# A change to a kernel

A Trainium2 kernel in raw Bass. Each change is traced through the code before it is run; then its result is given, and at the end why.

## The inputs

From the reference program:

~~~python
kernel_name = 'mk_macaron_d1_jaxref_r8_ac6f80'
~~~

The reference program's inputs, by name, type and shape:

~~~text
L0_attn_qkv: float32 [4, 1024, 128]
L0_attn_Wq: float32 [128, 128]
L0_attn_bq: float32 [128]
L0_attn_Wk: float32 [128, 32]
L0_attn_bk: float32 [32]
L0_attn_Wv: float32 [128, 32]
L0_attn_bv: float32 [32]
L0_attn_Wo: float32 [128, 128]
L0_attn_bo: float32 [128]
L0_attn_slopes: float32 [16]
L0_ffn_gate_w: float32 [8, 128]
L0_ffn_lb_bias: float32 [8]
L0_ffn_expert_gate_w: float32 [8, 64, 128]
L0_ffn_expert_up_w: float32 [8, 64, 128]
L0_ffn_expert_down_w: float32 [8, 128, 64]
L0_ffn_shared_gate_w: float32 [128, 128]
L0_ffn_shared_up_w: float32 [128, 128]
L0_ffn_shared_down_w: float32 [128, 128]
~~~

## The kernel

This version passes the check below. Parts that the changes do not touch are left out, as marked.

~~~python
from collections import namedtuple
from contextlib import ExitStack
import concourse.bass as bass
from concourse import mybir
F32 = mybir.dt.float32
BF16 = mybir.dt.bfloat16
ALU = mybir.AluOpType
ACT = mybir.ActivationFunctionType
AX = mybir.AxisListType
P = 128
BATCH, SEQ, DM = 4, 1024, 128
TILES = BATCH * SEQ // P
GT = 4
GN = GT * P
GROUPS = TILES // GT
HEADS, KVH, DH = 16, 4, 8
HPG = HEADS // KVH
UNITS = BATCH * KVH
EXPERTS, INTER = 8, 64
HT = (EXPERTS * INTER + 2 * INTER) // P
MT = EXPERTS * INTER // P
EPS = 1e-5
LOWEST = -3e38
QSCALE = float(DH) ** -0.5
BIAS_ROWS = 9
RUNS = [(0, 3), (1, 2), (2, 1)]
PARTS = sum(n for _, n in RUNS)
PRODS = DH * PARTS
K1 = BIAS_ROWS + PRODS
K2 = K1 + 2
RG = 64
SLOTS = 2
assert K2 <= RG and HPG == 2 * SLOTS
LOADS = 6
STORES = 2 * len(RUNS)
HEAD_ORDER = (0, 2, 1, 3)
HALF = 512
QT = HALF // P
STEPS = [(j, kt) for j in range(2) for kt in range(QT * (j + 1))]
NSTEP = len(STEPS)
NEXP = NSTEP * SLOTS
# ... lines 42 to 53 left out
PIECES = pass1_pieces()
NP1 = len(PIECES)
FIRST_HALF = sum(t < QT for t, *_ in PIECES)
SECOND_STACK = PIECES.index((0, 0, 4, 0, P, True))
PER_STEP = [4, 3, 2, 2, 4, 4, 4, 4, 4, 4, 2, 1]
assert sum(PER_STEP) == NP1 and len(PER_STEP) == NSTEP and NP1 % 2 == 0
STEP_START = [sum(PER_STEP[:s]) for s in range(NSTEP)]
RING, SBANK, OBANK = 3, 3, 7
START_ITEMS = NP1 + 1
UNIT_ITEMS = NP1 + 4
BO_PARTS = 8
EARLY = [range(0, 3), range(3, 9), range(9, 10)]
START_T = HPG + 10
W1_STEP = 0
EV1_STEP = 1
EV0_STEP = QT + 1
OT1_STEP = 3
OT0_STEP = 8
W0_STEP = 5
FFN_SEMS = ("ve", "rs", "xn", "T", "xT", "xA", "gl", "lg", "sig", "sel", "mT", "mk", "G", "U", "sg", "h", "tot", "tops",
            "wds", "Y", "yT", "T2", "x", "ch_up", "ch_down", "ve2", "rs2", "xn2", "Tb", "xTb", "Q", "K", "V", "qf", "k0",
            "kf", "pq", "pk", "ch_k", "v", "dw0", "dw1", "out")
FfnSems = namedtuple("FfnSems", FFN_SEMS)
def after(eng, sem, value):
    if not isinstance(value, int) or value > 0:
        eng.wait_ge(sem, value)
class Chain:
    def __init__(self, eng, sem):
        self.eng, self.sem = eng, sem
        self.base, self.n = 0, 0
    def at(self, base):
        self.base, self.n = base, 0
    def link(self, ins):
        self.n += 1
        ins.then_inc(self.sem, 1)
        self.eng.wait_ge(self.sem, self.base + self.n)
class Ring:
    def __init__(self):
        self.base, self.bank0, self.n = 0, 0, 0
    def unit(self, i, first):
        before = START_ITEMS if first else START_ITEMS - 1 + UNIT_ITEMS * i
        self.base, self.n = before, 0
        self.bank0 = (START_ITEMS if first else START_ITEMS - 1) % RING
    def take(self):
        at = self.bank0 + self.n, self.base + self.n
        self.n += 1
        return at[0] % RING, at[1]
assert UNIT_ITEMS % RING == 0
def over_groups(eng, body):
    body(0, 0, True, False)
    body(1, 1, False, False)
    body(2, 0, False, False)
    with eng.Fori(1, (GROUPS - 2) // 2) as r:
        body(2 * r + 1, 1, False, False)
        body(2 * r + 2, 0, False, False)
    body(GROUPS - 1, 1, False, True)
def over_units(body):
    for i in range(UNITS):
        body(i, i % 2, i == 0, i == UNITS - 1)
def macaron(nc, dram, out):
    ctx = ExitStack()
    with ctx:
        def sb(name, shape, dt=F32):
            return ctx.enter_context(nc.sbuf_tensor(name, shape, dt))
        def sem(name):
            return ctx.enter_context(nc.semaphore(name))
        ps = ctx.enter_context(nc.psum_tensor("ps", [P, 8, 512], F32))
        q_scr = nc.dram_tensor("q_scr", [BATCH, HEADS * DH, PARTS, SEQ], BF16, kind="Internal").ap()
        k_scr = nc.dram_tensor("k_scr", [BATCH, KVH * DH, PARTS, SEQ], BF16, kind="Internal").ap()
        bias_scr = nc.dram_tensor("bias_scr", [HEADS, BIAS_ROWS, SEQ], BF16, kind="Internal").ap()
# ... lines 124 to 130 left out
        ident_b = cb[:, 0, :]
# ... lines 132 to 153 left out
        h_all = sb("h_all", [P, GROUPS, HT, GN])
# ... lines 155 to 158 left out
        idle = sb("idle", [P, 4 + HPG])
# ... lines 160 to 175 left out
        v_all = sb("v_all", [P, UNITS, SEQ // P, DH])
        xnT_all = sb("xnT_all", [P, GROUPS, GN])
        qs = xnT_all[:, 0:GROUPS // 2, :].rearrange("p c n -> p (c n)").bitcast(BF16)\
            .rearrange("p (a h n) -> p a h n", a=2, h=SLOTS)
        ks = sb("ks", [P, 2, SEQ], BF16)
        vb = sb("vb", [P, 2, SEQ // P, 32])
        mx = sb("mx", [P, 2, 2, QT, HPG])
        mm_ = sb("mm_", [P, QT, HPG])
        wb = sb("wb", [P, QT, 2, 2, SLOTS], BF16)
        wt = sb("wt", [2 * HPG, 2, HALF], BF16)
        osb = sb("osb", [P, 2, HALF])
        krows = osb[0:RG + BIAS_ROWS].rearrange("p a n -> p (a n)")
        rden = sb("rden", [P, QT * HPG])
        attn = sb("attn", [P, UNITS, SEQ // P, HPG * DH])
        pr = h_all[:, 0:3, 0:HPG, :]
        masked = h_all[:, 3, 0:HPG // 2, :].rearrange("p a n -> p (a n)").bitcast(BF16)\
            .rearrange("p (a n) -> p a n", n=HALF)
        SW = TILES * EXPERTS
        choice = h_all[:, GROUPS - 1, 0:MT, :].rearrange("p a n -> p (a n)")
# ... lines 195 to 217 left out
        def ffn_sems(n):
            return FfnSems(*[sem(f"f{n}_{name}") for name in FFN_SEMS])
# ... lines 220 to 222 left out
        a_in = sem("a_in")
        a_out = sem("a_out")
        a_w = sem("a_w")
        a_wc = sem("a_wc")
        a_wd = [sem("a_wd_first"), sem("a_wd_second")]
        a_sc = sem("a_sc")
        a_ex = sem("a_ex")
        a_pv = sem("a_pv")
        a_ov = sem("a_ov")
        a_on = sem("a_on")
# ... lines 233 to 235 left out
        def xt(c):
            return x[:, bass.ds(c * GT, GT), :]
        def bank(b):
            return ps[:, b, :]
        @block.sync
        def _(sp):
            xd = dram["x"].rearrange("(c t p) f -> c p t f", t=GT, p=P)
            def load(names, s):
                for dst, name in names:
                    sp.dma_start(dst[tuple(slice(None) for _ in dst.shape)], dram[name]).then_inc(s, 16)
# ... lines 246 to 259 left out
            def store_parts(c, b, half):
                sp.wait_ge(f1.pq, c + 1)
                sp.wait_ge(f1.pk, c + 1)
                par = half
                n = slice(half * GN, half * GN + GN)
                dw = f1.dw1 if half else f1.dw0
                r = 0
                for part, products in RUNS:
                    sp.dma_start(q_scr[b, :, r:r + products, n],
                                 qp[:, par, part, None, :].broadcast_to([P, products, GN])).then_inc(dw, 16)
                    sp.dma_start(k_scr[b, :, r:r + products, n], kp[:, par, 0:products]).then_inc(dw, 16)
                    r += products
            def load_stack(i, par, g, half):
                s = a_ld[half][par]
                n = slice(half * HALF, half * HALF + HALF)
                for r in range(2):
                    at, h0 = RG * r, SLOTS * r
                    sp.dma_start(qs[at:at + BIAS_ROWS, par, :, n],
                                 bias_scr[HPG * g + h0:HPG * g + h0 + SLOTS, :, n].rearrange("h r n -> r h n"))\
                        .then_inc(s, 16)
                    sp.dma_start(ks[at + BIAS_ROWS:at + K1, par, n], k_units[i, :, n]).then_inc(s, 16)
                    sp.dma_start(qs[at + BIAS_ROWS:at + K1, par, :, n],
                                 q_units[i, h0:h0 + SLOTS, :, n].rearrange("h m n -> m h n")).then_inc(s, 16)
            def load_maxima(i, par, j):
                sp.wait_ge(a_wc, 2 * i + j + 1)
                for r in range(2):
                    sp.dma_start(qs[RG * r + K1:RG * r + K2, par, :, HALF * j:HALF * j + HALF],
                                 wt[HPG * r:HPG * r + HPG, j, :]).then_inc(a_wd[j], 16)
            store_parts(0, 0, 0)
            store_parts(1, 0, 1)
            sp.wait_ge(f1.dw0, 16 * STORES)
# ... lines 291 to 300 left out
            sp.wait_ge(f1.dw0, 16 * STORES * BATCH)
            sp.wait_ge(f1.dw1, 16 * STORES * BATCH)
            def reload(i, g):
                sp.wait_ge(a_pv, NSTEP * (i - 2) + 2 * QT)
                load_stack(i, g % 2, g, 0)
                sp.wait_ge(a_pv, NSTEP * (i - 1))
                load_stack(i, g % 2, g, 1)
            def unit_loads(i, par, first, last):
                load_maxima(i, par, 1)
                if not last:
                    load_maxima(i + 1, 1 - par, 0)
                if i + 2 < UNITS:
                    reload(i + 2, (i + 2) % KVH)
# ... lines 314 to 329 left out
            def clear_keys():
                pool.wait_ge(s_init, 2)
                pool.memset(ks[:, :, :], 1.0).then_inc(s_kz, 1)
                pool.wait_ge(s_kz, 1)
            def rsqrt(c, par, ve_sem, xn_sem, rs_sem):
                pool.wait_ge(ve_sem, c + 1)
                after(pool, xn_sem, c - 1)
                pool.tensor_tensor(rstd[:, par, :], ve[:, par, :], mhalf[:, :], ALU.pow).then_inc(rs_sem, 1)
                pool.wait_ge(rs_sem, c + 1)
            def split(c, par):
                pool.wait_ge(f1.k0, c + 1)
                pool.tensor_tensor(kres, kf[0:KVH * DH, :], kp[:, par, 0, :], ALU.subtract)
                pool.tensor_tensor(kp[:, par, 1, :], kf[0:KVH * DH, :], kp[:, par, 0, :], ALU.subtract).then_inc(f1.ch_k, 1)
                pool.wait_ge(f1.ch_k, c + 1)
                pool.tensor_tensor(kp[:, par, 2, :], kres, kp[:, par, 1, :], ALU.subtract).then_inc(f1.pk, 1)
                pool.wait_ge(f1.pk, c + 1)
            def down_body(c, par, first, last):
                rsqrt(c, par, f1.ve2, f1.xn2, f1.rs2)
                if not first:
                    split(c - 1, 1 - par)
# ... lines 350 to 357 left out
            def add_bo(n):
                w = TILES // BO_PARTS
                t = slice(n * w, n * w + w)
                pool.tensor_tensor(x[:, t, :], x[:, t, :], bo[:, None, :].broadcast_to([P, w, P]), ALU.add)\
                    .then_inc(o_bo, 1)
            def load_v(i, par):
                after(pool, a_pv, NSTEP * (i - 1))
                pool.tensor_copy(vb[:, par, :, 0:DH], v_all[:, i, :, :]).then_inc(a_vb, 1)
            def values_and_bo(i, par, first, last):
                if not last:
                    load_v(i + 1, 1 - par)
                if i < BO_PARTS:
                    add_bo(i)
# ... lines 371 to 376 left out
        def _(act):
# ... lines 378 to 392 left out
                def silu(k, b):
                    act.wait_ge(f.G, k + 1)
                    after(act, f.h, k - 1)
                    act.activation(sg[:, b, :], bank(3 + b), ACT.Silu).then_inc(f.sg, 1)
# ... lines 397 to 403 left out
                def mask_T(c, par):
                    act.wait_ge(f.mT, c + 1)
                    after(act, f.G, 0 if isinstance(c, int) and c < 2 else GROUPS + MT * (c - 1))
                    act.activation(maskT[:, par, :], ps[0:EXPERTS, 2, 0:GN // 2].bitcast(BF16), copy)\
                       .then_inc(f.mk, 1)
                def routed_tiles(c, par, first, last):
                    for n in range(MT):
                        silu(GROUPS + MT * c + n, n % 2)
                        if n == 2 and not last:
                            mask_T(c + 1, 1 - par)
# ... lines 414 to 420 left out
                def y_T(c, par):
                    act.wait_ge(f.Y, c + 1)
                    after(act, f.T2, c - 1)
                    act.activation(yT[:, par, :], bank(par), copy).then_inc(f.yT, 1)
                def xn_T(c, par):
                    act.wait_ge(f.Tb, c + 1)
                    after(act, f.K, c - 1)
                    act.activation(xnT[:, par, :], bank(4), copy).then_inc(f.xTb, 1)
# ... lines 429 to 442 left out
                def body(c, par, first, last):
                    if qkv and not first:
                        xn_T(c - 1, 1 - par)
                    if not last:
                        y_T(c + 1, 1 - par)
                    if qkv and not first:
                        qk(c - 1, 1 - par)
# ... lines 450 to 454 left out
            def out_evac(i, j):
                act.wait_ge(a_pv, NSTEP * i + (QT if j == 0 else NSTEP))
                after(act, a_on, 2 * i + j - 1)
                act.activation(osb[:, j, :], bank(OBANK), copy).then_inc(a_ov, 1)
            def attention():
                def body(i, par, first, last):
                    for s, (j, kt) in enumerate(STEPS):
                        lo = max(0, kt - QT * j) * P
                        after(act, a_pv, NSTEP * i + s - 2)
                        for p in range(SLOTS):
                            m = SLOTS * s + p
                            act.wait_ge(a_sc, NEXP * i + m + 1)
                            b = SBANK + 2 * p
                            act.activation(pr[:, s % 3, p:HPG:SLOTS, lo:HALF], ps[:, b:b + 2, lo:HALF], ACT.Exp)\
                               .then_inc(a_ex, 1)
                            if p == 0 and s == EV1_STEP and not first:
                                out_evac(i - 1, 1)
                            if p == 0 and s == EV0_STEP:
                                out_evac(i, 0)
                over_units(body)
                out_evac(UNITS - 1, 1)
            def out_proj():
                def body(c, par, first, last):
                    act.wait_ge(o_T, c + 1)
                    after(act, o_y, c - 1)
                    act.activation(yT[:, par, :], bank(par), copy).then_inc(o_aT, 1)
                over_groups(act, body)
# ... lines 482 to 489 left out
        def _(dve):
            V = ALU
# ... lines 492 to 530 left out
            def ln_apply(c, par, s_rs, s_T, s_xn):
                after(dve, s_T, c)
                dve.wait_ge(s_rs, c + 1)
                for t in range(GT):
                    ins = dve.tensor_scalar(xn[:, t, :], x[:, c * GT + t, :], mv[:, par, t, 0:1],
                                            rstd[:, par, t:t + 1], V.subtract, V.mult)
                ins.then_inc(s_xn, 1)
            def ffn_up(f, load_sem):
                ch = Chain(dve, f.ch_up)
                LN_LINKS, TOP_LINKS = 2, 18
                def hidden(k, b, c, tile):
                    dve.wait_ge(f.U, k + 1)
                    dve.wait_ge(f.sg, k + 1)
                    dve.tensor_tensor(h_all[:, c, tile, :], bank(5 + b), sg[:, b, :], V.mult).then_inc(f.h, 1)
# ... lines 545 to 564 left out
                def wide(a):
                    return a[:, :, None].broadcast_to([P, TILES, EXPERTS])
# ... lines 567 to 581 left out
                def mask(c, par):
                    after(dve, f.mT, c - 1)
                    dve.tensor_copy(unsel_g[:, par, :, :], unsel[:, bass.ds(c * GT, GT), :]).then_inc(f.sel, 1)
# ... lines 585 to 632 left out
            def ffn_down(f, qkv):
                ch = Chain(dve, f.ch_down)
                LN_LINKS, SPLIT_LINKS = 2, 2
                LINKS = LN_LINKS + SPLIT_LINKS
                def split(c, par):
                    dve.wait_ge(f.qf, c + 1)
                    ch.link(dve.tensor_tensor(qres, qf[:, :], qp[:, par, 0, :], V.subtract))
                    ch.link(dve.tensor_copy(qp[:, par, 1, :], qres))
                    dve.tensor_tensor(qp[:, par, 2, :], qres, qp[:, par, 1, :], V.subtract).then_inc(f.pq, 1)
                def values(c, b, half):
                    dve.wait_ge(f.V, c + 1)
                    vin = bank(7).rearrange("p (t w) -> p t w", t=GT)[:, :, KVH * DH:2 * KVH * DH]\
                        .rearrange("p t (g d) -> p g t d", g=KVH)
                    dve.tensor_copy(v_all[:, bass.ds(KVH * b, KVH), GT * half:GT * half + GT, :], vin)\
                       .then_inc(f.v, 1)
                def body(c, par, first, last, batch=None):
                    if batch is not None:
                        values(c - 2, batch, par)
                    dve.wait_ge(f.T2, c + 1)
                    dve.tensor_tensor(xt(c), xt(c), bank(2 + par).rearrange("p (t f) -> p t f", t=GT), V.add)\
                       .then_inc(f.x, 1)
                    if qkv:
                        ch.at(0 if first else LINKS * c - SPLIT_LINKS)
                        dve.wait_ge(f.x, c + 1)
                        ln_stats(c, par, ch, f.ve2)
                        ln_apply(c, par, f.rs2, f.Tb, f.xn2)
                        if last:
                            for n in EARLY[0]:
                                reduce(n)
                        if not first:
                            split(c - 1, 1 - par)
                if not qkv:
# ... lines 665 to 672 left out
                body(GROUPS - 1, 1, False, True, BATCH - 2)
                values(GROUPS - 2, BATCH - 1, 0)
                for n in EARLY[1]:
                    reduce(n)
                ch.at(LINKS * GROUPS - SPLIT_LINKS)
                split(GROUPS - 1, 1)
                values(GROUPS - 1, BATCH - 1, 1)
            ring = Ring()
            def reduce(n):
                t, h, per, k0, w, diag = PIECES[n]
                b, done = ring.take()
                dve.wait_ge(a_in, done + 1)
                if w == P:
                    m = mx[:, :, 0, 0, h:h + SLOTS]
                else:
                    m = mx[:, t // QT, 0 if diag else 1, t % QT, h:h + per]
                if diag and per == 1:
                    after(dve, a_out, done - 3)
                    dve.memset(idle[:, 4 + h:5 + h], 0.0)
                    dve.tensor_tensor_reduce(out=masked[:, h, 0:w], in0=ps[:, b, 0:w],
                                             in1=mask_w[:, HALF - w:HALF], scale=1.0, scalar=LOWEST,
                                             op0=V.add, op1=V.max, accum_out=m).then_inc(a_out, 1)
                else:
                    src = ps[:, b, 0:per * w].rearrange("p (h w) -> p h w", h=per)
                    if w == P:
                        src = ps[:, b, :].rearrange("p (j h w) -> p j h w", j=2, h=SLOTS)
                    dve.tensor_reduce(m, src, AX.X, V.max).then_inc(a_out, 1)
                return done + 1
            def attention():
                ch = Chain(dve, a_ch)
                def rows_out(i, par, j):
                    b, done = ring.take()
                    dve.wait_ge(a_in, done + 1)
                    after(dve, a_wd[j], 32 * i)
                    dve.tensor_copy(wt[:, j, :], ps[0:2 * HPG, b, 0:HALF // 2].bitcast(BF16)).then_inc(a_wc, 1)
                    dve.wait_ge(a_wc, 2 * i + j + 1)
                    dve.memset(idle[:, 0:1], 0.0).then_inc(a_out, 1)
                def maxima(i, j, done):
                    dve.wait_ge(a_out, done)
                    m = mx[:, 0, 0]
                    if j:
                        m = mm_[:, :, :]
                        ch.link(dve.tensor_tensor(m, mx[:, 1, 0], mx[:, 1, 1], V.max))
                    after(dve, a_wc, 2 * i + j)
                    m = m.rearrange("p t (r s) -> p t r s", r=2)
                    ch.link(dve.tensor_scalar(wb[:, :, :, 0, :], m, -1.0, None, V.mult))
                    dve.scalar_tensor_tensor(out=wb[:, :, :, 1, :], in0=m, scalar=-1.0, in1=wb[:, :, :, 0, :],
                                             op0=V.mult, op1=V.subtract).then_inc(a_w, 1)
                def normalise(i, j):
                    b, done = ring.take()
                    after(dve, a_on, 2 * i + j)
                    dve.wait_ge(a_in, done + 1)
                    o = bank(b).rearrange("p (m e) -> p m e", m=QT * HPG)
                    ch.link(dve.reciprocal(rden[:, :], o[:, :, DH]))
                    dve.tensor_tensor(
                        attn[:, i, QT * j:QT * j + QT, :].rearrange("p t (h d) -> p (t h) d", h=HPG),
                        o[:, :, 0:DH], rden[:, :, None].broadcast_to([P, QT * HPG, DH]), V.mult)\
                       .then_inc(a_on, 1)
                    dve.wait_ge(a_on, 2 * i + j + 1)
                    dve.memset(idle[:, 0:1], 0.0).then_inc(a_out, 1)
                for n in range(EARLY[1][-1] + 1, NP1):
                    done = reduce(n)
                    if n == FIRST_HALF - 1:
                        maxima(0, 0, done)
                    if n == START_T:
                        rows_out(0, 0, 0)
                maxima(0, 1, done)
                START_LINKS = 3
                UNIT_LINKS = 2 + 3
                def body(i, par, first, last):
                    ch.at(START_LINKS + UNIT_LINKS * i - (0 if first else 1))
                    ring.unit(i, first)
                    for s in range(NSTEP):
                        if not last:
                            for n in range(STEP_START[s], STEP_START[s] + PER_STEP[s]):
                                done = reduce(n)
                                if n == FIRST_HALF - 1:
                                    maxima(i + 1, 0, done)
                        if s == W1_STEP:
                            rows_out(i, par, 1)
                        if s == OT1_STEP and not first:
                            normalise(i - 1, 1)
                        if s == OT0_STEP:
                            normalise(i, 0)
                        if s == W0_STEP and not last:
                            rows_out(i + 1, 1 - par, 0)
                    if not last:
                        maxima(i + 1, 1, done)
                over_units(body)
                normalise(UNITS - 1, 1)
            def out_proj():
                def gather(c, b, half, par):
                    after(dve, o_T, c - 1)
                    src = attn[:, bass.ds(KVH * b, KVH), GT * half:GT * half + GT, :]
                    dve.tensor_copy(sg[:, par, :].rearrange("p (t g e) -> p g t e", t=GT, g=KVH), src)\
                       .then_inc(o_an, 1)
                def residual(c, par):
                    dve.wait_ge(o_y, c + 1)
                    dve.tensor_tensor(xt(c), xt(c), bank(2 + par).rearrange("p (t f) -> p t f", t=GT), V.add)\
                       .then_inc(o_x, 1)
                dve.wait_ge(a_on, 2 * UNITS)
                dve.wait_ge(o_bo, BO_PARTS)
                gather(0, 0, 0, 0)
                gather(1, 0, 1, 1)
                gather(2, 1, 0, 0)
                residual(0, 0)
                gather(3, 1, 1, 1)
                residual(1, 1)
                with dve.Fori(1, BATCH - 1) as b:
                    gather(2 * b + 2, b + 1, 0, 0)
                    residual(2 * b, 0)
                    gather(2 * b + 3, b + 1, 1, 1)
                    residual(2 * b + 1, 1)
                residual(GROUPS - 2, 0)
                residual(GROUPS - 1, 1)
                dve.wait_ge(o_x, GROUPS)
# ... lines 789 to 796 left out
        def _(pe):
            def mm(o, l, r, start=True, stop=True):
                return pe.matmul(o, l, r, start=start, stop=stop, skip_group_check=True)
            def turn(src, b):
                for t in range(GT):
                    ins = pe.transpose(ps[:, b, t * P:(t + 1) * P], src(t), ident)
                return ins
# ... lines 804 to 809 left out
                def mask_gate(b, tile, mask):
                    mm(bank(3 + b), esel[:, tile * P:(tile + 1) * P], mask, start=False).then_inc(f.G, 1)
# ... lines 812 to 861 left out
            def ffn_down(f, qkv):
# ... lines 863 to 871 left out
                def project(c, par):
                    pe.wait_ge(f.xTb, c + 1)
                    after(pe, f.qf, c)
                    mm(bank(5), wq[:, :], xnT[:, par, :]).then_inc(f.Q, 1)
                    after(pe, f.k0, c)
                    mm(ps[0:2 * KVH * DH, 6, :], wkv[:, :], xnT[:, par, :]).then_inc(f.K, 1)
                def v_T(c):
                    pe.wait_ge(f.kf, c + 1)
                    after(pe, f.v, c)
                    turn(lambda t: kf[:, t * P:(t + 1) * P], 7).then_inc(f.V, 1)
                def xn_T(c):
                    pe.wait_ge(f.xn2, c + 1)
                    after(pe, f.xTb, c)
                    turn(lambda t: xn[:, t, :], 4).then_inc(f.Tb, 1)
                def body(c, par, first, last):
                    if not last:
                        down(c + 1, 1 - par, 0 if first or not qkv else 1 if isinstance(c, int) and c == 1 else 2)
                    pe.wait_ge(f.yT, c + 1)
                    after(pe, f.x, c - 1)
                    turn(lambda t: yT[:, par, t * P:(t + 1) * P], 2 + par).then_inc(f.T2, 1)
                    if qkv and last:
                        v_T(c - 2)
                        xn_T(c - 1)
                        pe.wait_ge(a_ld[0][0], 16 * LOADS)
                        pe.wait_ge(s_ks0, 4)
                        pe.wait_ge(f.x, GROUPS)
                        for n in EARLY[0]:
                            piece(n, 0)
                    if qkv and not first:
                        project(c - 1, 1 - par)
                pe.wait_ge(f.wds, 1)
                down(0, 0)
                over_groups(pe, body)
                if qkv:
                    xn_T(GROUPS - 1)
                    v_T(GROUPS - 2)
                    for n in EARLY[1]:
                        piece(n, 0)
                    project(GROUPS - 1, 1)
                    for n in EARLY[2]:
                        piece(n, 0)
                    v_T(GROUPS - 1)
            ring = Ring()
            def slot():
                b, done = ring.take()
                after(pe, a_out, done - RING + 1)
                return b
            def piece(n, par):
                t, h0, per, k0, w, diag = PIECES[n]
                at = RG * (h0 // SLOTS)
                b = slot()
                for k in range(per):
                    half, h = k // SLOTS, h0 % SLOTS + k % SLOTS
                    q0, key0 = (t + QT * half) * P, k0 + HALF * half
                    ins = mm(ps[:, b, k * w:k * w + w], qs[at:at + K1, par, h, q0:q0 + P],
                             ks[at:at + K1, par, key0:key0 + w], start=k == 0, stop=per == 1)
                if per > 1:
                    o = ps[:, b, 0:per * w].rearrange("p (s n) -> p s n", s=per)
                    mask = mask_qk[at:at + RG, :, None, :].broadcast_to([RG, 2, per, P])
                    mm(o[:, :, w - P:w], spread[at:at + RG, 0, :], mask[:, 0], start=False)
                    ins = mm(o[:, :, w - RG:w], spread[at:at + RG, 1, :], mask[:, 1, :, RG:P], start=False)
                ins.then_inc(a_in, 1)
            def maxima_T(i, j):
                b = slot()
                pe.wait_ge(a_w, 2 * i + j + 1)
                o = ps[0:2 * HPG, b, 0:HALF // 2].bitcast(BF16)
                for t in range(QT):
                    ins = pe.transpose(o[:, t * P:(t + 1) * P], wb[:, t].rearrange("p a b c -> p (a b c)"), ident_b)
                ins.then_inc(a_in, 1)
            def out_T(i, j):
                b = slot()
                pe.wait_ge(a_ov, 2 * i + j + 1)
                turn(lambda t: osb[:, j, t * P:(t + 1) * P], b).then_inc(a_in, 1)
            def score(i, s, p, par):
                j, kt = STEPS[s]
                lo = max(0, kt - QT * j) * P
                diag = kt >= QT * j
                after(pe, a_ex, NEXP * i + SLOTS * s + p - 1)
                for r in range(2):
                    at = RG * r
                    ins = mm(ps[:, SBANK + 2 * p + r, lo:HALF], ks[at:at + K2, par, kt * P:(kt + 1) * P],
                             qs[at:at + K2, par, p, HALF * j + lo:HALF * j + HALF], stop=not diag)
                if diag:
                    for half, w in enumerate((RG, P)):
                        for r in range(2):
                            rows = slice(RG * r, RG * r + RG)
                            ins = mm(ps[:, SBANK + 2 * p + r, lo:lo + w], spread[rows, half, :],
                                     mask_kq[rows, half, 0:w], start=False)
                ins.then_inc(a_sc, 1)
            def times_v(i, s, par):
                j, kt = STEPS[s]
                lo = max(0, kt - QT * j) * P
                last = kt == QT * (j + 1) - 1
                pe.wait_ge(a_ex, NEXP * i + SLOTS * (s + 1))
                if s == 0:
                    pe.wait_ge(a_vb, i + 1)
                if kt == 0:
                    after(pe, a_ov, 2 * i + j)
                for h in range(HPG):
                    ins = mm(ps[32 * h:32 * h + 32, OBANK, lo:HALF], vb[:, par, kt, :], pr[:, s % 3, h, lo:HALF],
                             start=(kt == 0), stop=last)
                ins.then_inc(a_pv, 1)
            def attention():
                def next_stack(i, par, half):
                    pe.wait_ge(a_ld[half][1 - par], 8 * LOADS * (i + 3 if par else i + 2))
                pe.wait_ge(a_ld[1][0], 16 * LOADS)
                for n in range(EARLY[2][-1] + 1, NP1):
                    piece(n, 0)
                    if n == START_T:
                        maxima_T(0, 0)
                pe.wait_ge(a_wd[0], 32)
                for p in range(SLOTS):
                    score(0, 0, p, 0)
                def body(i, par, first, last):
                    ring.unit(i, first)
                    for s in range(NSTEP):
                        todo = [] if last else list(range(STEP_START[s], STEP_START[s] + PER_STEP[s]))
                        if s + 1 == QT:
                            pe.wait_ge(a_wd[1], 32 * (i + 1))
                        if s + 1 == NSTEP and not last:
                            pe.wait_ge(a_wd[0], 32 * (i + 2))
                        if 0 in todo:
                            next_stack(i, par, 0)
                        for p in range(SLOTS):
                            if s + 1 < NSTEP:
                                score(i, s + 1, p, par)
                            elif not last:
                                score(i + 1, 0, p, 1 - par)
                            for n in todo[p * len(todo) // 2:(p + 1) * len(todo) // 2]:
                                if n == SECOND_STACK:
                                    next_stack(i, par, 1)
                                piece(n, 1 - par)
                        if s:
                            times_v(i, s - 1, par)
                        elif not first:
                            times_v(i - 1, NSTEP - 1, 1 - par)
                        if s == W1_STEP:
                            maxima_T(i, 1)
                        if s == OT1_STEP and not first:
                            out_T(i - 1, 1)
                        if s == OT0_STEP:
                            out_T(i, 0)
                        if s == W0_STEP and not last:
                            maxima_T(i + 1, 0)
                over_units(body)
                times_v(UNITS - 1, NSTEP - 1, 1)
                out_T(UNITS - 1, 1)
            def out_proj():
                def attention_T(c, par):
                    pe.wait_ge(o_an, c + 1)
                    after(pe, o_aT, c - 1)
                    turn(lambda t: sg[:, par, t * P:(t + 1) * P], par).then_inc(o_T, 1)
                def body(c, par, first, last):
                    if not last:
                        attention_T(c + 1, 1 - par)
                    pe.wait_ge(o_aT, c + 1)
                    after(pe, o_x, c - 1)
                    for t in range(GT):
                        ins = mm(ps[:, 2 + par, t * P:(t + 1) * P], yT[:, par, t * P:(t + 1) * P], wo[:, :])
                    ins.then_inc(o_y, 1)
                attention_T(0, 0)
                over_groups(pe, body)
# ... lines 1034 to 1043 left out
def kernel(L0_attn_qkv, L0_attn_Wq, L0_attn_bq, L0_attn_Wk, L0_attn_bk, L0_attn_Wv, L0_attn_bv, L0_attn_Wo,
# ... lines 1045 to 1049 left out
    def arr(a):
        return np.ascontiguousarray(np.asarray(a))
    at = np.arange(P)
# ... lines 1053 to 1056 left out
    for n, (block, half) in enumerate([(m, half) for m in (ident, future_k.T, future_k) for half in range(2)]):
# ... lines 1058 to 1068 left out
    def up(experts, shared):
        w = np.concatenate([arr(experts).reshape(EXPERTS * INTER, DM), arr(shared)], 0)
        return arr(w.T.reshape(DM, HT, P))
# ... lines 1072 to 1090 left out
    dram = {n: nc.dram_tensor(f"in_{n}", a.shape, F32, kind="ExternalInput").ap() for n, a in data.items()}
    out = nc.dram_tensor("out", (BATCH * SEQ, DM), F32, kind="ExternalOutput").ap()
# ... lines 1093 to 1096 left out
~~~

## The check

Each version is built for the chip and then run in the instruction-level simulator with its race detector on. The run must end, and the outputs must be finite and agree with the reference within bounds. A version can fail by a data race, a semaphore race, a deadlock, NaN or inf, wrong values, a read of memory that it has not written, or a refusal by the build. The simulator fills memory that was never written with NaN and refuses most reads of bytes that still belong to an earlier tile. The race detector takes semaphore waits and drains, with what follows from them, as order. Queue order serves between TensorE's matmuls and transposes, except in the row-tile case below; on another engine it does not order a compute instruction's write after an earlier compute instruction's read, whatever the distance. It also counts as data races, when nothing orders them, two engines on one PSUM bank and 32-partition quadrant, reads included; two matmuls from different row tiles of one tiling mode into one bank and quadrant; and two Pool instructions in which different Q7 cores both read or both write the same 16 partitions, the cores being counted from each operand's start partition. A wait on an engine's compute instruction covers its earlier compute instructions. Most reads of SBUF or PSUM bytes last written under another tensor's name are refused, padding included.

## Change 1, to the kernel above

~~~diff
--- before.py
+++ after.py
@@ -55,20 +55,22 @@
 NP1 = len(PIECES)
 FIRST_HALF = sum(t < QT for t, *_ in PIECES)
 SECOND_STACK = PIECES.index((0, 0, 4, 0, P, True))
-PER_STEP = [4, 3, 2, 2, 4, 4, 4, 4, 4, 4, 2, 1]
-assert sum(PER_STEP) == NP1 and len(PER_STEP) == NSTEP and NP1 % 2 == 0
-STEP_START = [sum(PER_STEP[:s]) for s in range(NSTEP)]
+PER_STEP = [(0, 3, 0, 0), (0, 0, 2, 0), (0, 2, 2, 1), (1, 0, 2, 0), (0, 1, 1, 0), (1, 2, 0, 1),
+            (1, 0, 1, 2), (0, 0, 2, 0), (2, 1, 1, 2), (0, 0, 1, 1), (1, 0, 1, 1), (1, 1, 0, 0)]
+assert sum(map(sum, PER_STEP)) == NP1 and len(PER_STEP) == NSTEP
+def part(s, k):
+    start = sum(map(sum, PER_STEP[:s])) + sum(PER_STEP[s][:k])
+    return range(start, start + PER_STEP[s][k])
 RING, SBANK, OBANK = 3, 3, 7
-START_ITEMS = NP1 + 1
-UNIT_ITEMS = NP1 + 4
+LAG, PR_BUFS = 2, 5
 BO_PARTS = 8
 EARLY = [range(0, 3), range(3, 9), range(9, 10)]
 START_T = HPG + 10
 W1_STEP = 0
-EV1_STEP = 1
-EV0_STEP = QT + 1
-OT1_STEP = 3
-OT0_STEP = 8
+EV1_STEP = 3
+EV0_STEP = QT + LAG
+OT1_STEP = 5
+OT0_STEP = 6
 W0_STEP = 5
 FFN_SEMS = ("ve", "rs", "xn", "T", "xT", "xA", "gl", "lg", "sig", "sel", "mT", "mk", "G", "U", "sg", "h", "tot", "tops",
             "wds", "Y", "yT", "T2", "x", "ch_up", "ch_down", "ve2", "rs2", "xn2", "Tb", "xTb", "Q", "K", "V", "qf", "k0",
@@ -89,16 +91,11 @@
         self.eng.wait_ge(self.sem, self.base + self.n)
 class Ring:
     def __init__(self):
-        self.base, self.bank0, self.n = 0, 0, 0
-    def unit(self, i, first):
-        before = START_ITEMS if first else START_ITEMS - 1 + UNIT_ITEMS * i
-        self.base, self.n = before, 0
-        self.bank0 = (START_ITEMS if first else START_ITEMS - 1) % RING
-    def take(self):
-        at = self.bank0 + self.n, self.base + self.n
-        self.n += 1
-        return at[0] % RING, at[1]
-assert UNIT_ITEMS % RING == 0
+        self.emptied = []
+    def take(self, sem, value):
+        n = len(self.emptied)
+        self.emptied.append((sem, value))
+        return n % RING, n
 def over_groups(eng, body):
     body(0, 0, True, False)
     body(1, 1, False, False)
@@ -181,14 +178,14 @@
         vb = sb("vb", [P, 2, SEQ // P, 32])
         mx = sb("mx", [P, 2, 2, QT, HPG])
         mm_ = sb("mm_", [P, QT, HPG])
-        wb = sb("wb", [P, QT, 2, 2, SLOTS], BF16)
-        wt = sb("wt", [2 * HPG, 2, HALF], BF16)
+        wb = sb("wb", [P, 2, 2, SLOTS, QT], BF16)
+        wt = sb("wt", [2 * HPG * QT, 2, P], BF16)
         osb = sb("osb", [P, 2, HALF])
         krows = osb[0:RG + BIAS_ROWS].rearrange("p a n -> p (a n)")
         rden = sb("rden", [P, QT * HPG])
         attn = sb("attn", [P, UNITS, SEQ // P, HPG * DH])
-        pr = h_all[:, 0:3, 0:HPG, :]
-        masked = h_all[:, 3, 0:HPG // 2, :].rearrange("p a n -> p (a n)").bitcast(BF16)\
+        pr = h_all[:, 0:PR_BUFS, 0:HPG, :]
+        masked = h_all[:, PR_BUFS, 0:HPG // 2, :].rearrange("p a n -> p (a n)").bitcast(BF16)\
             .rearrange("p (a n) -> p a n", n=HALF)
         SW = TILES * EXPERTS
         choice = h_all[:, GROUPS - 1, 0:MT, :].rearrange("p a n -> p (a n)")
@@ -283,8 +280,11 @@
             def load_maxima(i, par, j):
                 sp.wait_ge(a_wc, 2 * i + j + 1)
                 for r in range(2):
-                    sp.dma_start(qs[RG * r + K1:RG * r + K2, par, :, HALF * j:HALF * j + HALF],
-                                 wt[HPG * r:HPG * r + HPG, j, :]).then_inc(a_wd[j], 16)
+                    w = HPG * QT
+                    sp.dma_start(qs[RG * r + K1:RG * r + K2, par, :, HALF * j:HALF * j + HALF]
+                                 .rearrange("m s (t n) -> m s t n", t=QT),
+                                 wt[w * r:w * r + w, j, :].rearrange("(m s t) n -> m s t n", m=2, s=SLOTS))\
+                        .then_inc(a_wd[j], 16)
             store_parts(0, 0, 0)
             store_parts(1, 0, 1)
             sp.wait_ge(f1.dw0, 16 * STORES)
@@ -301,9 +301,9 @@
             sp.wait_ge(f1.dw0, 16 * STORES * BATCH)
             sp.wait_ge(f1.dw1, 16 * STORES * BATCH)
             def reload(i, g):
-                sp.wait_ge(a_pv, NSTEP * (i - 2) + 2 * QT)
+                sp.wait_ge(a_ex, NEXP * (i - 2) + SLOTS * 2 * QT)
                 load_stack(i, g % 2, g, 0)
-                sp.wait_ge(a_pv, NSTEP * (i - 1))
+                sp.wait_ge(a_ex, NEXP * (i - 1))
                 load_stack(i, g % 2, g, 1)
             def unit_loads(i, par, first, last):
                 load_maxima(i, par, 1)
@@ -460,12 +460,12 @@
                 def body(i, par, first, last):
                     for s, (j, kt) in enumerate(STEPS):
                         lo = max(0, kt - QT * j) * P
-                        after(act, a_pv, NSTEP * i + s - 2)
+                        after(act, a_pv, NSTEP * i + s - PR_BUFS + 1)
                         for p in range(SLOTS):
                             m = SLOTS * s + p
                             act.wait_ge(a_sc, NEXP * i + m + 1)
                             b = SBANK + 2 * p
-                            act.activation(pr[:, s % 3, p:HPG:SLOTS, lo:HALF], ps[:, b:b + 2, lo:HALF], ACT.Exp)\
+                            act.activation(pr[:, (NSTEP * i + s) % PR_BUFS, p:HPG:SLOTS, lo:HALF], ps[:, b:b + 2, lo:HALF], ACT.Exp)\
                                .then_inc(a_ex, 1)
                             if p == 0 and s == EV1_STEP and not first:
                                 out_evac(i - 1, 1)
@@ -658,7 +658,7 @@
                         ln_apply(c, par, f.rs2, f.Tb, f.xn2)
                         if last:
                             for n in EARLY[0]:
-                                reduce(n)
+                                reduce(0, n)
                         if not first:
                             split(c - 1, 1 - par)
                 if not qkv:
@@ -673,21 +673,22 @@
                 body(GROUPS - 1, 1, False, True, BATCH - 2)
                 values(GROUPS - 2, BATCH - 1, 0)
                 for n in EARLY[1]:
-                    reduce(n)
+                    reduce(0, n)
                 ch.at(LINKS * GROUPS - SPLIT_LINKS)
                 split(GROUPS - 1, 1)
                 values(GROUPS - 1, BATCH - 1, 1)
             ring = Ring()
-            def reduce(n):
+            def reduce(i, n):
                 t, h, per, k0, w, diag = PIECES[n]
-                b, done = ring.take()
-                dve.wait_ge(a_in, done + 1)
+                done = NP1 * i + n + 1
+                b, at = ring.take(a_out, done)
+                dve.wait_ge(a_in, at + 1)
                 if w == P:
                     m = mx[:, :, 0, 0, h:h + SLOTS]
                 else:
                     m = mx[:, t // QT, 0 if diag else 1, t % QT, h:h + per]
                 if diag and per == 1:
-                    after(dve, a_out, done - 3)
+                    after(dve, a_out, done - HPG)
                     dve.memset(idle[:, 4 + h:5 + h], 0.0)
                     dve.tensor_tensor_reduce(out=masked[:, h, 0:w], in0=ps[:, b, 0:w],
                                              in1=mask_w[:, HALF - w:HALF], scale=1.0, scalar=LOWEST,
@@ -697,57 +698,51 @@
                     if w == P:
                         src = ps[:, b, :].rearrange("p (j h w) -> p j h w", j=2, h=SLOTS)
                     dve.tensor_reduce(m, src, AX.X, V.max).then_inc(a_out, 1)
-                return done + 1
             def attention():
                 ch = Chain(dve, a_ch)
                 def rows_out(i, par, j):
-                    b, done = ring.take()
-                    dve.wait_ge(a_in, done + 1)
+                    b, at = ring.take(a_wc, 2 * i + j + 1)
+                    dve.wait_ge(a_in, at + 1)
                     after(dve, a_wd[j], 32 * i)
-                    dve.tensor_copy(wt[:, j, :], ps[0:2 * HPG, b, 0:HALF // 2].bitcast(BF16)).then_inc(a_wc, 1)
-                    dve.wait_ge(a_wc, 2 * i + j + 1)
-                    dve.memset(idle[:, 0:1], 0.0).then_inc(a_out, 1)
-                def maxima(i, j, done):
-                    dve.wait_ge(a_out, done)
+                    dve.tensor_copy(wt[:, j, :], ps[0:2 * HPG * QT, b, 0:P // 2].bitcast(BF16)).then_inc(a_wc, 1)
+                def maxima(i, j):
+                    dve.wait_ge(a_out, NP1 * i + (NP1 if j else FIRST_HALF))
                     m = mx[:, 0, 0]
                     if j:
                         m = mm_[:, :, :]
                         ch.link(dve.tensor_tensor(m, mx[:, 1, 0], mx[:, 1, 1], V.max))
                     after(dve, a_wc, 2 * i + j)
-                    m = m.rearrange("p t (r s) -> p t r s", r=2)
-                    ch.link(dve.tensor_scalar(wb[:, :, :, 0, :], m, -1.0, None, V.mult))
-                    dve.scalar_tensor_tensor(out=wb[:, :, :, 1, :], in0=m, scalar=-1.0, in1=wb[:, :, :, 0, :],
+                    m = m.rearrange("p t (r s) -> p r s t", r=2)
+                    ch.link(dve.tensor_scalar(wb[:, :, 0, :, :], m, -1.0, None, V.mult))
+                    dve.scalar_tensor_tensor(out=wb[:, :, 1, :, :], in0=m, scalar=-1.0, in1=wb[:, :, 0, :, :],
                                              op0=V.mult, op1=V.subtract).then_inc(a_w, 1)
                 def normalise(i, j):
-                    b, done = ring.take()
+                    b, at = ring.take(a_on, 2 * i + j + 1)
                     after(dve, a_on, 2 * i + j)
-                    dve.wait_ge(a_in, done + 1)
+                    dve.wait_ge(a_in, at + 1)
                     o = bank(b).rearrange("p (m e) -> p m e", m=QT * HPG)
                     ch.link(dve.reciprocal(rden[:, :], o[:, :, DH]))
                     dve.tensor_tensor(
                         attn[:, i, QT * j:QT * j + QT, :].rearrange("p t (h d) -> p (t h) d", h=HPG),
                         o[:, :, 0:DH], rden[:, :, None].broadcast_to([P, QT * HPG, DH]), V.mult)\
                        .then_inc(a_on, 1)
-                    dve.wait_ge(a_on, 2 * i + j + 1)
-                    dve.memset(idle[:, 0:1], 0.0).then_inc(a_out, 1)
                 for n in range(EARLY[1][-1] + 1, NP1):
-                    done = reduce(n)
+                    reduce(0, n)
                     if n == FIRST_HALF - 1:
-                        maxima(0, 0, done)
+                        maxima(0, 0)
                     if n == START_T:
                         rows_out(0, 0, 0)
-                maxima(0, 1, done)
+                maxima(0, 1)
                 START_LINKS = 3
                 UNIT_LINKS = 2 + 3
                 def body(i, par, first, last):
                     ch.at(START_LINKS + UNIT_LINKS * i - (0 if first else 1))
-                    ring.unit(i, first)
                     for s in range(NSTEP):
                         if not last:
-                            for n in range(STEP_START[s], STEP_START[s] + PER_STEP[s]):
-                                done = reduce(n)
+                            for n in range(part(s, 0).start, part(s, 3).stop):
+                                reduce(i + 1, n)
                                 if n == FIRST_HALF - 1:
-                                    maxima(i + 1, 0, done)
+                                    maxima(i + 1, 0)
                         if s == W1_STEP:
                             rows_out(i, par, 1)
                         if s == OT1_STEP and not first:
@@ -757,7 +752,7 @@
                         if s == W0_STEP and not last:
                             rows_out(i + 1, 1 - par, 0)
                     if not last:
-                        maxima(i + 1, 1, done)
+                        maxima(i + 1, 1)
                 over_units(body)
                 normalise(UNITS - 1, 1)
             def out_proj():
@@ -896,7 +891,7 @@
                         pe.wait_ge(s_ks0, 4)
                         pe.wait_ge(f.x, GROUPS)
                         for n in EARLY[0]:
-                            piece(n, 0)
+                            piece(0, n)
                     if qkv and not first:
                         project(c - 1, 1 - par)
                 pe.wait_ge(f.wds, 1)
@@ -906,20 +901,22 @@
                     xn_T(GROUPS - 1)
                     v_T(GROUPS - 2)
                     for n in EARLY[1]:
-                        piece(n, 0)
+                        piece(0, n)
                     project(GROUPS - 1, 1)
                     for n in EARLY[2]:
-                        piece(n, 0)
+                        piece(0, n)
                     v_T(GROUPS - 1)
             ring = Ring()
-            def slot():
-                b, done = ring.take()
-                after(pe, a_out, done - RING + 1)
+            def slot(emptied_by, value):
+                b, n = ring.take(emptied_by, value)
+                if n >= RING:
+                    pe.wait_ge(*ring.emptied[n - RING])
                 return b
-            def piece(n, par):
+            def piece(i, n):
                 t, h0, per, k0, w, diag = PIECES[n]
+                par = i % 2
                 at = RG * (h0 // SLOTS)
-                b = slot()
+                b = slot(a_out, NP1 * i + n + 1)
                 for k in range(per):
                     half, h = k // SLOTS, h0 % SLOTS + k % SLOTS
                     q0, key0 = (t + QT * half) * P, k0 + HALF * half
@@ -932,14 +929,12 @@
                     ins = mm(o[:, :, w - RG:w], spread[at:at + RG, 1, :], mask[:, 1, :, RG:P], start=False)
                 ins.then_inc(a_in, 1)
             def maxima_T(i, j):
-                b = slot()
+                b = slot(a_wc, 2 * i + j + 1)
                 pe.wait_ge(a_w, 2 * i + j + 1)
-                o = ps[0:2 * HPG, b, 0:HALF // 2].bitcast(BF16)
-                for t in range(QT):
-                    ins = pe.transpose(o[:, t * P:(t + 1) * P], wb[:, t].rearrange("p a b c -> p (a b c)"), ident_b)
-                ins.then_inc(a_in, 1)
+                pe.transpose(ps[0:2 * HPG * QT, b, 0:P // 2].bitcast(BF16), wb.rearrange("p r m s t -> p (r m s t)"),
+                             ident_b).then_inc(a_in, 1)
             def out_T(i, j):
-                b = slot()
+                b = slot(a_on, 2 * i + j + 1)
                 pe.wait_ge(a_ov, 2 * i + j + 1)
                 turn(lambda t: osb[:, j, t * P:(t + 1) * P], b).then_inc(a_in, 1)
             def score(i, s, p, par):
@@ -968,7 +963,8 @@
                 if kt == 0:
                     after(pe, a_ov, 2 * i + j)
                 for h in range(HPG):
-                    ins = mm(ps[32 * h:32 * h + 32, OBANK, lo:HALF], vb[:, par, kt, :], pr[:, s % 3, h, lo:HALF],
+                    ins = mm(ps[32 * h:32 * h + 32, OBANK, lo:HALF], vb[:, par, kt, :],
+                             pr[:, (NSTEP * i + s) % PR_BUFS, h, lo:HALF],
                              start=(kt == 0), stop=last)
                 ins.then_inc(a_pv, 1)
             def attention():
@@ -976,35 +972,37 @@
                     pe.wait_ge(a_ld[half][1 - par], 8 * LOADS * (i + 3 if par else i + 2))
                 pe.wait_ge(a_ld[1][0], 16 * LOADS)
                 for n in range(EARLY[2][-1] + 1, NP1):
-                    piece(n, 0)
+                    piece(0, n)
                     if n == START_T:
                         maxima_T(0, 0)
                 pe.wait_ge(a_wd[0], 32)
                 for p in range(SLOTS):
                     score(0, 0, p, 0)
                 def body(i, par, first, last):
-                    ring.unit(i, first)
+                    def pieces(s, k):
+                        for n in () if last else part(s, k):
+                            if n == 0:
+                                next_stack(i, par, 0)
+                            if n == SECOND_STACK:
+                                next_stack(i, par, 1)
+                            piece(i + 1, n)
                     for s in range(NSTEP):
-                        todo = [] if last else list(range(STEP_START[s], STEP_START[s] + PER_STEP[s]))
+                        pieces(s, 0)
                         if s + 1 == QT:
                             pe.wait_ge(a_wd[1], 32 * (i + 1))
                         if s + 1 == NSTEP and not last:
                             pe.wait_ge(a_wd[0], 32 * (i + 2))
-                        if 0 in todo:
-                            next_stack(i, par, 0)
                         for p in range(SLOTS):
                             if s + 1 < NSTEP:
                                 score(i, s + 1, p, par)
                             elif not last:
                                 score(i + 1, 0, p, 1 - par)
-                            for n in todo[p * len(todo) // 2:(p + 1) * len(todo) // 2]:
-                                if n == SECOND_STACK:
-                                    next_stack(i, par, 1)
-                                piece(n, 1 - par)
-                        if s:
-                            times_v(i, s - 1, par)
+                            pieces(s, 1 + p)
+                        if s >= LAG:
+                            times_v(i, s - LAG, par)
                         elif not first:
-                            times_v(i - 1, NSTEP - 1, 1 - par)
+                            times_v(i - 1, NSTEP + s - LAG, 1 - par)
+                        pieces(s, 3)
                         if s == W1_STEP:
                             maxima_T(i, 1)
                         if s == OT1_STEP and not first:
@@ -1014,7 +1012,8 @@
                         if s == W0_STEP and not last:
                             maxima_T(i + 1, 0)
                 over_units(body)
-                times_v(UNITS - 1, NSTEP - 1, 1)
+                for s in range(NSTEP - LAG, NSTEP):
+                    times_v(UNITS - 1, s, 1)
                 out_T(UNITS - 1, 1)
             def out_proj():
                 def attention_T(c, par):
~~~

### Trace

1. Diff, hunk by hunk.
 - `PER_STEP` becomes 4-tuples; `part(s, k)` is new; `START_ITEMS` and `UNIT_ITEMS` go; `LAG, PR_BUFS = 2, 5`; EV1 1→3, EV0 5→6, OT1 3→5, OT0 8→6.
 - `Ring` keeps a list `emptied` of (semaphore, value).
 - `wb` is [P,2,2,SLOTS,QT], `wt` is [32,2,128]; `pr` takes h_all groups 0–4, `masked` group 5.
 - `load_maxima` gets 4-dim patterns from 16 `wt` partitions.
 - `reload` waits `a_ex` instead of `a_pv`.
 - ACT: `pr` slot `(NSTEP*i+s) % PR_BUFS`, with a new `a_pv` wait.
 - DVE: `reduce(i, n)` counts pieces only on `a_out`; `rows_out` and `normalise` lose a self-wait and an idle memset each; `maxima` uses the new layout.
 - PE: `slot(sem, value)`, `piece(i, n)`, one transpose in `maxima_T`, `times_v` two steps late, `pieces(s, k)` at four points.

2. Counts. The old list sums to 38. The new tuples sum per step to 3,2,5,3,2,4,4,2,6,2,3,2, also 38, over 12 steps, so the assert holds. `part(0,1)` = 0..2; step 3 holds n=10,11,12; step 5 ends at 18; step 11 ends at 37.

3. Ring order. PE in a step issues parts 0..3, then maxima_T(i,1), out_T(i-1,1), out_T(i,0), maxima_T(i+1,0) under W1, OT1, OT0, W0. DVE takes parts 0..3 as one range, then rows_out, normalise, normalise, rows_out in that order. At s=5 both take (i-1,1) and then the maxima item. The start agrees: 0..14, maxima item, 15..37. Each engine has its own list, appended in the same order, so bank n%3 agrees.

4. Emptying. Item n waits on `ring.emptied[n - RING]`. A piece is emptied at `a_out` = 38i+n+1, which is exactly what its reduce raises; a maxima item by `a_wc` 2i+j+1, raised by the copy reading the bank; an out item by `a_on` 2i+j+1, raised by the second reader. Item 3 waits `a_out`≥1, as before. No extra `a_out` increment remains, since both memsets that raised it are removed. Each bank's reader is ordered before its next write, row tiles included.

5. Removed DVE waits: `a_wc` after the copy and `a_on` after the multiply. Is `wt` rewritten safely? `after(dve, a_wd[j], 32 * i)` waits for the DMA that itself waited `a_wc`. Is `rden`? `after(dve, a_on, 2 * i + j)` precedes the reciprocal. `wb` is rewritten after `a_wc`≥2i+j, raised after the PE transpose. `mm_` is rewritten after rows_out waited on `a_in`, behind `a_w`. `mx[:,0,0]` is rewritten in the next body, after rows_out(i,0) in the same way. These close.

6. `masked[:, h]`: the wait is `done - HPG`, that is piece n-4 finished. The old bound, in 0-based items, was the same in an unbroken run. It covers the last writer if one head's diagonal per-1 pieces are at least four apart; `pass1_pieces` is left out, but the old bound needed the same distance. `maxima` waits 38i+12 or 38i+38, where 12 is `FIRST_HALF` if the t<4 pieces are 2+4+4+2.

7. Scores and `pr`. exp(i,s) waits `a_pv` ≥ 12i+s-4. The slot was last used by global step 12i+s-5, whose times_v raises exactly 12i+s-4. The PE issues that times_v at step s-3, before score s at step s-1. The first trips wait on nothing; a middle trip, i=3 s=2, waits 34 = times_v(2,9), issued at s=11 of body 2. Reads use the same modulus and the same `lo:HALF`, so nothing unwritten is read.

8. Bank 7 and deadlock. times_v(i,0) at s=2 needs `a_ov` 2i, from out_evac(i-1,1) after exp(i,3,p0). That exp needs score(i,3,0), issued at s=2 before times_v, and `a_pv` 12i, issued at s=1. No cycle. times_v(i,4) at s=6 needs out_evac(i,0) after exp(6,p0): its score is issued at s=5 and `a_pv` 12i+4 comes from s=5. score(i,7,1) needs exp(6,1), behind that evacuation, which is already served. `osb` reuse waits `a_on` 2i+j-1; normalise(i-2,1) and normalise(i-1,0) are in body i-1. out_T at s=5 and s=6 find their evacuations at ACT steps 3 and 6. The tail runs times_v(15,10) and (15,11), so `a_pv` reaches 192 before out_evac(15,1).

9. `reload`. For unit i+1 it waits `a_ex` ≥ 24(i-1)+16: exp(7,1) done, so score(7,1) done through `a_sc`. Half 0 of qs is read at s=0..3 and ks tiles 0..3 up to s=7; later scores use half 1. The second wait, 24i, covers s=11. Earlier pieces of that unit precede those scores on the PE. The DMA overwrite is ordered. times_v never reads qs or ks, so dropping `a_pv` loses nothing. `load_v` still waits 12(i-1).

10. SP cycle? PE s=3 needs load_maxima(i,1), queued behind reload(i+1), which needs all exps of unit i-1. Their last score is issued at s=10 of body i-1 and their `a_pv` needs are older. s=11 needs load_maxima(i+1,0), after rows_out(i+1,0) at s=5, whose maxima runs at n=11 in step 3. No cycle.

11. h_all overlay. masked in group 5 is first written in EARLY[0] behind `a_in`; PE issued down(7) in body 6, earlier, and the wait covers it. Exps into groups 3 and 4 follow `a_sc`, likewise. FFN 2 rewrites after `a_on` 32. `choice` is group 7. Whether a hidden alias uses groups 4–5 then is not printed.

12. New maxima layout. `wb` columns are r·16+m·8+s·4+t, 32 in all. `m` as [P,r,s,t] matches `wb[:, :, 0, :, :]`; three free dims. The transpose gives [32,128] bf16 in 64 fp32 words of one bank, even and unit step. The copy to `wt[:, j, :]` is [32,128]. For stack r, rows 16r..16r+15 go to qs row K1+m, slot s, column 128t+n: the intended query.

13. The DMA source `"(m s t) n -> m s t n"` steps partitions in dims 1 and 2. The Trainium skill warns that a non-leading SBUF dim stepping whole partitions mis-addresses. Here m, s, t step 8, 4, 1, so together they cover 16 partitions in order, without reordering. The old DMA already paired [2,2,512] with [4,512], so the builder reconciled such a split. Whether it merges here, or accepts four dims, is not shown; this remains a risk of F or H. `wb.rearrange` called on the tensor itself rather than a slice is a lesser one.

14. Weighing. No race, miscount or cycle was found. The riskiest new access is the `wt`→`qs` DMA, closed only if its in-order partitions collapse to dim 0; the `pr` reuse is closed by `NSTEP * i + s - PR_BUFS + 1`. If it fails, a build refusal or wrong values at that DMA come first. A pass is forecast.

Verdict before the run: it passes the check (chance of passing: 76 in 100).

### Result

The version was refused by the build.

~~~text
AssertionError: Cannot rearrange SBTensorHandle or PSumTensorHandle across different partitions
  line 1092, in kernel: macaron(nc, dram, out)
  line 237, in macaron: @block.sync
  line 314, in _: load_maxima(0, 0, 0)
  line 286, in load_maxima: wt[w * r:w * r + w, j, :].rearrange("(m s t) n -> m s t n", m=2, s=SLOTS))\
~~~

## Trying a fix

Step 13 named this access as the risk. The refused call is `wt[w * r:w * r + w, j, :].rearrange("(m s t) n -> m s t n", ...)`: it splits the 16 `wt` partitions, which the message's "across different partitions" forbids. Each destination row and slot needs four consecutive partitions, so separate transfers supply them without that split.

~~~diff
--- before.py
+++ after.py
@@ -281,9 +281,11 @@
                 sp.wait_ge(a_wc, 2 * i + j + 1)
                 for r in range(2):
-                    w = HPG * QT
-                    sp.dma_start(qs[RG * r + K1:RG * r + K2, par, :, HALF * j:HALF * j + HALF]
-                                 .rearrange("m s (t n) -> m s t n", t=QT),
-                                 wt[w * r:w * r + w, j, :].rearrange("(m s t) n -> m s t n", m=2, s=SLOTS))\
-                        .then_inc(a_wd[j], 16)
+                    for m in range(2):
+                        for s in range(SLOTS):
+                            row = RG * r + K1 + m
+                            at = QT * (HPG * r + SLOTS * m + s)
+                            sp.dma_start(qs[row:row + 1, par, s, HALF * j:HALF * j + HALF]
+                                         .rearrange("m (t n) -> m t n", t=QT),
+                                         wt[at:at + QT, j, :]).then_inc(a_wd[j], 16)
             store_parts(0, 0, 0)
             store_parts(1, 0, 1)
@@ -704,5 +706,5 @@
                     b, at = ring.take(a_wc, 2 * i + j + 1)
                     dve.wait_ge(a_in, at + 1)
-                    after(dve, a_wd[j], 32 * i)
+                    after(dve, a_wd[j], 128 * i)
                     dve.tensor_copy(wt[:, j, :], ps[0:2 * HPG * QT, b, 0:P // 2].bitcast(BF16)).then_inc(a_wc, 1)
                 def maxima(i, j):
@@ -976,5 +978,5 @@
                     if n == START_T:
                         maxima_T(0, 0)
-                pe.wait_ge(a_wd[0], 32)
+                pe.wait_ge(a_wd[0], 128)
                 for p in range(SLOTS):
                     score(0, 0, p, 0)
@@ -990,7 +992,7 @@
                         pieces(s, 0)
                         if s + 1 == QT:
-                            pe.wait_ge(a_wd[1], 32 * (i + 1))
+                            pe.wait_ge(a_wd[1], 128 * (i + 1))
                         if s + 1 == NSTEP and not last:
-                            pe.wait_ge(a_wd[0], 32 * (i + 2))
+                            pe.wait_ge(a_wd[0], 128 * (i + 2))
                         for p in range(SLOTS):
                             if s + 1 < NSTEP:
~~~

Each source is now a plain slice of four partitions, and each destination one `qs` row, so no rearrange crosses partitions. Eight transfers of 16 make 128 per unit and half, which all four printed waits now count. The builder must still pair [1, 4, 128] with [4, 128]; the earlier [2, 2, 512] with [4, 512] supports that. A left-out `a_wd` wait, or `wb.rearrange` on the bare tensor, could still fail. A pass is likelier than not. Chance of passing: 70 in 100.

The patched version passed the check.

The pass confirms that the build takes plain slices and that the four printed waits agree with eight transfers, though the count edits were not tested apart from the split. The patch cures the fault for the check; the patched version was not run on a chip. It gives up the two larger transfers per unit and half. The forecast's worries about left-out `a_wd` waits and `wb.rearrange` did not come true.

## Why change 1 failed

The rule comes from the message: a rearrange of an `SBTensorHandle` or `PSumTensorHandle` may not break up its partition dim. The Trainium skill's DMA page gives a separate reason to keep such a split out of a DMA: the DGE takes the partition from dim 0 only. Before the change the source was `wt[HPG * r:HPG * r + HPG, j, :]`, a plain slice, so the partition dim stayed whole.

On a chip. The build refuses this version, so no program exists and nothing reaches a chip.

The trace in hindsight. Step 13 stood at the right line and left it open: "The old DMA already paired [2,2,512] with [4,512], so the builder reconciled such a split." That pairing showed only that unequal shapes with one element count are accepted. That the steps 8, 4 and 1 cover 16 partitions in order was assumed to matter, but the refusal comes at the rearrange itself. The printed rearranges `"p c n -> p (c n)"` and `"p t (r s) -> p r s t"` keep `p` whole and first. Step 13 put a refusal among the likely failures, while the forecast remained a pass.

Step 8 credits the wait for `a_pv` 12i to exp(i,3), whose own wait is 12i-1; 12i is the wait of out_evac(i-1,1), and the conclusion of no cycle is unchanged. The refused version never ran. The patched version ran to the end with the rest of the change in place, which agrees with steps 3 to 12 in finding no race, miscount or cycle there.

To carry over. When a change adds a rearrange to an SBUF or PSUM operand that is an `SBTensorHandle` or `PSumTensorHandle`, check that the partition dim stays whole and first; a split of it is refused even where the pieces would merge back in order.
